# A change to a kernel

A Trainium2 kernel in Tile for eight cores. Each change is traced through the code before it is run; then its result is given, and at the end why.

## The inputs

From the reference program:

~~~python
kernel_name = 'mk_xattn_ffn_d1_seqx_r2_a49de9'
~~~

The reference program's inputs, by name, type and shape, before any split over the cores:

~~~text
x: bfloat16 [2, 2048, 512]
ctx_768: bfloat16 [2, 77, 384]
L0_xattn_Wq: bfloat16 [512, 512]
L0_xattn_Wk: bfloat16 [384, 512]
L0_xattn_Wv: bfloat16 [384, 512]
L0_xattn_Wo: bfloat16 [512, 512]
L0_xattn_bo: bfloat16 [512]
L0_ffn_gate_w: bfloat16 [8, 512]
L0_ffn_w1: bfloat16 [8, 512, 2048]
L0_ffn_w2: bfloat16 [8, 2048, 512]
~~~

## The kernel

This version passes the check below.

~~~python
import numpy as np
import ml_dtypes
import concourse.bass as bass
from concourse import mybir
DT = mybir.dt
BF = DT.bfloat16
F32 = DT.float32
I32 = DT.int32
U32 = DT.uint32
ACT = mybir.ActivationFunctionType
OP = mybir.AluOpType
AX = mybir.AxisListType
ALL8 = ("core_a", "core_b", "hbm")
G = [list(range(8))]
NB, T, D, H, DH, NE, F, NK, CK = 2, 2048, 512, 8, 64, 8, 2048, 77, 384
K = 512
EPS = 1e-5
BIG = 4096.0
STEPS = [2.0**19, 2.0**14, 2.0**9, 2.0**4, 1.0]
def input_shard_spec():
    return {
        "x": (None, ALL8, None),
        "L0_ffn_w1": (ALL8, None, None),
        "L0_ffn_w2": (ALL8, None, None),
    }
def _const_bf():
    p = np.arange(128)
    tri = (p[:, None] < p[None, :]).astype(np.float64)
    ones = np.ones((128, 128))
    iota = np.tile(p[None, :].astype(np.float64), (128, 1))
    sel = np.zeros((128, H, NK))
    for h in range(H):
        sel[h, h, :] = -1.0
    vals = np.zeros((128, 16, 2))
    vals[:, :, 0] = np.arange(16)[None, :]
    vals[:, :, 1] = p[:, None]
    parts = [tri, ones, iota, vals.reshape(128, -1)]
    offs = np.cumsum([0] + [q.shape[1] for q in parts])
    bf = ml_dtypes.bfloat16
    return np.eye(128).astype(bf), sel[:8].reshape(8, -1).astype(bf), np.concatenate(parts, 1).astype(bf), [int(o) for o in offs]
def _const_f32():
    rows = []
    for r, s in enumerate(STEPS):
        rows.append(np.arange(32) * s)
    for r, s in enumerate(STEPS):
        rows.append(np.full(32, s))
    return np.tile(np.concatenate(rows)[None, :], (128, 1)).astype(np.float32)
def drain(g, n=10**6):
    for _ in range(n):
        if next(g, StopIteration) is StopIteration:
            return False
    return True
def kernel(tc, ins, outs):
    nc = tc.nc
    x, ctx, out = ins["x"], ins["ctx_768"], outs[0]
    id_np, sel_np, cb_np, co = _const_bf()
    cf_np = _const_f32()
    id_d = nc.inline_tensor(id_np, name="idbf")
    sel_d = nc.inline_tensor(sel_np, name="selbf")
    cb_d = nc.inline_tensor(cb_np, name="cbf")
    cf_d = nc.inline_tensor(cf_np, name="cf32")
    agd = [nc.dram_tensor(f"agd{b}", [T, D], BF) for b in range(NB)]
    dns0 = nc.dram_tensor("dns0", [T, D], BF)
    dns1 = [nc.dram_tensor(f"dns1{h}", [T, D // 2], BF) for h in range(2)]
    ET = mybir.EngineType
    with (
        tc.sbuf_pool(name="cst", bufs=1) as cst,
        tc.sbuf_pool(name="wk", bufs=2) as wk,
        tc.psum_pool(name="pb", bufs=4) as pb,
        tc.psum_pool(name="pt", bufs=2) as pt,
        tc.psum_pool(name="ps", bufs=2) as ps,
        tc.manual_schedule(engines={ET.PE, ET.DVE, ET.Activation, ET.Pool, ET.SP}),
    ):
        V_, A_, P_, G_ = nc.vector, nc.scalar, nc.tensor, nc.gpsimd
        identt = cst.tile([128, 128], BF, name="identt")
        selt = cst.tile([128, H * NK], BF, name="selt")
        cb = cst.tile([128, cb_np.shape[1]], BF, name="cb")
        cf = cst.tile([128, cf_np.shape[1]], F32, name="cf")
        xt = cst.tile([128, NB, 2, D], BF, name="xt")
        ctx_t = cst.tile([NK, NB, CK], BF, name="ctx_t")
        wq = cst.tile([128, 4, D], BF, name="wq")
        wkk = cst.tile([128, 3, D], BF, name="wkk")
        wv = cst.tile([128, 3, D], BF, name="wv")
        wo = cst.tile([128, 4, D], BF, name="wo")
        bo = cst.tile([128, D], BF, name="bo")
        gw = cst.tile([NE, D], BF, name="gw")
        w1 = cst.tile([128, 4, F], BF, name="w1")
        w2 = cst.tile([128, 16, D], BF, name="w2")
        zt = cst.tile([128, 2, D], BF, name="zt")
        warm = cst.tile([128, 512], BF, name="warm")
        ident = identt[:]
        tri = cb[:, co[0] : co[1]]
        ones = cb[:, co[1] : co[2]]
        iota = cb[:, co[2] : co[3]]
        vals = cb[:, co[3] : co[4]].rearrange("p (c v) -> p c v", v=2)
        sel = selt[:].rearrange("p (h j) -> p h j", h=H)
        iot = [cf[:, r * 32 : (r + 1) * 32] for r in range(5)]
        V_.memset(warm[:], 0.0)
        mhalf = cst.tile([128, 2], F32, name="mhalf")
        mxz = cst.tile([128, NB, 2, 128], BF, name="mxz")
        row1 = cst.tile([128, 128], BF, name="row1")
        G_.memset(selt[:], 0.0)
        G_.memset(mhalf[:], -0.5)
        kbd = cst.tile([128, NB, 4, 2 * NK], BF, name="kbd")
        v1 = cst.tile([NK, NB, H, DH + 1], BF, name="v1")
        G_.memset(kbd[:], 0.0)
        G_.memset(mxz[:], 0.0)
        G_.memset(bo[:], 0.0)
        G_.memset(row1[:], 0.0)
        G_.memset(row1[0:1, :], 1.0)
        G_.memset(v1[:, :, :, DH : DH + 1], 1.0)
        nc.sync.dma_start(out=xt[:, 0], in_=x[0].rearrange("(t p) d -> p t d", p=128))
        nc.scalar.dma_start(out=identt[:], in_=id_d[:, :])
        nc.sync.dma_start(out=ctx_t[:], in_=ctx[:, :, :].rearrange("b j c -> j b c"))
        nc.scalar.dma_start(out=wkk[:], in_=ins["L0_xattn_Wk"][:, :].rearrange("(t p) f -> p t f", p=128))
        nc.sync.dma_start(out=wq[:], in_=ins["L0_xattn_Wq"][:, :].rearrange("(t p) f -> p t f", p=128))
        nc.scalar.dma_start(out=selt[0:8], in_=sel_d[:, :])
        nc.sync.dma_start(out=wv[:], in_=ins["L0_xattn_Wv"][:, :].rearrange("(t p) f -> p t f", p=128))
        nc.sync.dma_start(out=wo[:], in_=ins["L0_xattn_Wo"][:, :].rearrange("(t p) f -> p t f", p=128))
        nc.sync.dma_start(out=bo[0:1], in_=ins["L0_xattn_bo"][:].unsqueeze(0))
        nc.sync.dma_start(out=xt[:, 1], in_=x[1].rearrange("(t p) d -> p t d", p=128))
        nc.sync.dma_start(out=gw[:], in_=ins["L0_ffn_gate_w"][:, :])
        nc.sync.dma_start(out=cb[:], in_=cb_d[:, :])
        nc.sync.dma_start(out=cf[:], in_=cf_d[:, :])
        for q in range(4):
            nc.sync.dma_start(out=w1[:, q], in_=ins["L0_ffn_w1"][0, q * 128 : (q + 1) * 128, :])
        def warmup(n):
            pw = pb.tile([128, 512], F32, name="pw", tag="big")
            for _ in range(n):
                P_.matmul(pw[:], lhsT=warm[:, 0:128], rhs=warm[:], start=True, stop=True)
        ctxT = cst.tile([128, 3, NB, NK], BF, name="ctxT")
        def ctx_transposes():
            for b in range(NB):
                p_t = pt.tile([128, 3, 128], BF, name="p_t", tag="tr")
                for t in range(3):
                    P_.transpose(p_t[:, t, :NK], ctx_t[:, b, t * 128 : (t + 1) * 128], ident[:NK, :NK])
                A_.copy(ctxT[:, :, b], p_t[:, :, :NK])
        def k_proj():
            for i in range(4):
                pk = ps.tile([128, NB, NK], F32, name="pk", tag="s")
                for t in range(3):
                    P_.matmul(
                        pk[:].rearrange("p b j -> p (b j)"),
                        lhsT=wkk[:, t, i * 128 : (i + 1) * 128],
                        rhs=ctxT[:, t].rearrange("p b j -> p (b j)"),
                        start=t == 0,
                        stop=t == 2,
                    )
                V_.tensor_copy(kbd[0:64, :, i, 0:NK], pk[0:64])
                A_.copy(kbd[64:128, :, i, NK : 2 * NK], pk[64:128])
        def v_proj(b):
            pv = pb.tile([NK, D], F32, name="pv", tag="big")
            for t in range(3):
                P_.matmul(pv[:], lhsT=ctxT[:, t, b], rhs=wv[:, t], start=t == 0, stop=t == 2)
            A_.copy(v1[:, b, :, 0:DH], pv[:].rearrange("p (h d) -> p h d", h=H))
        gwT = cst.tile([128, 4, NE], BF, name="gwT")
        def gw_transposes():
            pg = pt.tile([128, 4, NE], BF, name="pg", tag="tr")
            for t in range(4):
                P_.transpose(pg[:, t], gw[:, t * 128 : (t + 1) * 128], ident[:NE, :NE])
            A_.copy(gwT[:], pg[:])
        x1 = cst.tile([128, NB, 2, D], F32, name="x1")
        def ln_stats(mv, rs, srcs):
            sts = []
            for src in srcs:
                st = wk.tile([128, 6], F32, name="st", bufs=4)
                V_.bn_stats(st[:], src)
                sts.append(st)
            for i, st in enumerate(sts):
                V_.bn_aggr(mv[:, i], st[:])
            V_.tensor_scalar(rs, mv[:, :, 1], EPS, None, op0=OP.add)
            G_.tensor_tensor(rs, rs, mhalf[:, : len(sts)], op=OP.pow)
        def transpose_to(dst, src, cp):
            p_t = pt.tile([128, 4, 128], BF, name="p_t4", tag="tr")
            for t in range(4):
                P_.transpose(p_t[:, t], src[:, t * 128 : (t + 1) * 128], ident)
            cp(dst, p_t[:])
        vcp, acp = V_.tensor_copy, A_.copy
        probs, xl2 = {}, {}
        def attention(b):
            mv = wk.tile([128, 2, 2], F32, name="mv")
            rs = wk.tile([128, 2], F32, name="rs")
            ln_stats(mv[:], rs[:], [xt[:, b, 0], xt[:, b, 1]])
            yield "stats"
            xlT = wk.tile([128, 4, 256], BF, name="xlT")
            xls = []
            for t in range(2):
                xl = wk.tile([128, D], BF, name="xl")
                V_.tensor_scalar(xl[:], xt[:, b, t], mv[:, t, 0:1], rs[:, t : t + 1], op0=OP.subtract, op1=OP.mult)
                xls.append(xl)
            yield "xl"
            for t in range(2):
                transpose_to(xlT[:, :, t * 128 : (t + 1) * 128], xls[t][:], acp if t == 0 or b == 1 else vcp)
            yield "xlT"
            qT = wk.tile([128, 4, 256], BF, name="qT")
            for i in range(4):
                pq = pb.tile([128, 256], F32, name="pq", tag="big")
                for t in range(4):
                    P_.matmul(pq[:], lhsT=wq[:, t, i * 128 : (i + 1) * 128], rhs=xlT[:, t], start=t == 0, stop=t == 3)
                (acp if i % 2 == 0 or b == 1 else vcp)(qT[:, i], pq[:])
            yield "q"
            mT = wk.tile([128, 256], BF, name="mT")
            p_m = pt.tile([128, 256], BF, name="p_m", tag="tr")
            mx = mxz[:, b]
            for t in range(2):
                for hf in range(2):
                    psm = pb.tile([128, 4, NK], F32, name="psm", tag="big")
                    for i in range(2):
                        P_.matmul(
                            psm[:, 2 * i : 2 * i + 2].rearrange("p a j -> p (a j)"),
                            lhsT=qT[:, 2 * hf + i, t * 128 : (t + 1) * 128],
                            rhs=kbd[:, b, 2 * hf + i],
                            start=True,
                            stop=True,
                        )
                    V_.tensor_reduce(mx[:, t, 4 * hf : 4 * hf + 4], psm[:], axis=AX.X, op=OP.max)
                yield f"max{t}"
            for t in range(2):
                P_.transpose(p_m[:, t * 128 : (t + 1) * 128], mx[:, t], ident)
            acp(mT[:], p_m[:])
            yield "mT"
            eT = []
            for i in range(4):
                pe_ = pb.tile([NK, 2, 256], F32, name="pe_", tag="big")
                for a in range(2):
                    P_.matmul(pe_[:, a], lhsT=kbd[:, b, i, a * NK : (a + 1) * NK], rhs=qT[:, i], start=True, stop=False)
                    P_.matmul(pe_[:, a], lhsT=sel[:, 2 * i + a], rhs=mT[:], start=False, stop=True)
                e = wk.tile([NK, 2, 256], BF, name="eT", bufs=4)
                A_.activation(e[:], pe_[:], ACT.Exp, scale=DH**-0.5)
                eT.append(e)
            yield "exp"
            at = wk.tile([128, 2, H, DH], BF, name="at", bufs=1)
            for hf in range(2):
                for t in range(2):
                    po = pb.tile([128, 4, DH + 1], F32, name="pav", tag="big")
                    for h in range(4):
                        hh = 4 * hf + h
                        P_.matmul(po[:, h], lhsT=eT[hh // 2][:, hh % 2, t * 128 : (t + 1) * 128], rhs=v1[:, b, hh], start=True, stop=True)
                    rc = wk.tile([128, 4], F32, name="rc", bufs=4)
                    V_.reciprocal(rc[:], po[:, :, DH])
                    V_.tensor_tensor(
                        at[:, t, 4 * hf : 4 * hf + 4],
                        po[:, :, 0:DH],
                        rc[:].unsqueeze(2).to_broadcast([128, 4, DH]),
                        op=OP.mult,
                    )
                    yield f"av{hf}{t}"
            aT = wk.tile([128, 4, 256], BF, name="aT", bufs=1)
            for t in range(2):
                transpose_to(aT[:, :, t * 128 : (t + 1) * 128], at[:, t].rearrange("p h d -> p (h d)"), acp)
                yield f"aT{t}"
            xl2[b] = wk.tile([128, 2, D], BF, name="xl2")
            mv = wk.tile([128, 2, 2], F32, name="mv2")
            rs = wk.tile([128, 2], F32, name="rs2")
            pys = []
            for t in range(2):
                py = pb.tile([128, D], F32, name="py", tag="big")
                P_.matmul(py[:], lhsT=ident, rhs=xt[:, b, t], start=True, stop=False)
                P_.matmul(py[:], lhsT=row1[:], rhs=bo[:], start=False, stop=False)
                pys.append(py)
            yield "py"
            for t in range(2):
                for i in range(4):
                    P_.matmul(pys[t][:], lhsT=aT[:, i, t * 128 : (t + 1) * 128], rhs=wo[:, i], start=False, stop=i == 3)
            yield "wo"
            nb = wk.tile([128, 1], F32, name="nb")
            for t in range(2):
                ln_stats(mv[:, t : t + 1], rs[:, t : t + 1], [pys[t][:]])
                yield f"st2{t}"
            V_.scalar_tensor_tensor(nb[:], mv[:, 0, 0:1], -1.0, rs[:, 0:1], op0=OP.mult, op1=OP.mult)
            A_.activation(xl2[b][:, 0], pys[0][:], ACT.Identity, bias=nb[:], scale=rs[:, 0:1])
            V_.tensor_scalar(xl2[b][:, 1], pys[1][:], mv[:, 1, 0:1], rs[:, 1:2], op0=OP.subtract, op1=OP.mult)
            yield "ln2"
            psc = ps.tile([128, 2, NE], F32, name="psc", tag="s")
            x2T = wk.tile([128, 4, 256], BF, name="x2T", bufs=1)
            for t in range(2):
                transpose_to(x2T[:, :, t * 128 : (t + 1) * 128], xl2[b][:, t], acp if t == 0 else vcp)
            yield "x2T"
            for t in range(2):
                for i in range(4):
                    P_.matmul(psc[:, t], lhsT=x2T[:, i, t * 128 : (t + 1) * 128], rhs=gwT[:, i], start=i == 0, stop=i == 3)
            yield "psc"
            m8 = wk.tile([128, 2], F32, name="m8")
            s8 = wk.tile([128, 2], F32, name="s8")
            e8 = wk.tile([128, 2, NE], F32, name="e8")
            V_.tensor_reduce(m8[:], psc[:], axis=AX.X, op=OP.max, negate=True)
            for t in range(2):
                A_.activation(e8[:, t], psc[:, t], ACT.Exp, bias=m8[:, t : t + 1], accum_out=s8[:, t : t + 1])
            V_.reciprocal(s8[:], s8[:])
            pp = wk.tile([128, NE, 2], F32, name="pp")
            V_.tensor_tensor(
                pp[:].rearrange("p e t -> p t e"), e8[:], s8[:].unsqueeze(2).to_broadcast([128, 2, NE]), op=OP.mult
            )
            probs[b] = pp
            yield "probs"
            for t in range(2):
                acp(x1[:, b, t], pys[t][:])
            yield "x1"
        V = {}
        def exchange(b):
            V[b] = cst.tile([128, 8, 2], F32, name=f"V{b}")
            with tc.collective(replica_groups=G, shared_outs=[V[b][:]], sems=1) as cc:
                inc = cc.remote_dma_broadcast_einops(V[b][:], probs[b][:], remote_sem=cc.sems[0], rearrange="R p S t -> S p R t")
                cc.wait_inc(cc.sems[0], inc, acquire=[V[b][:]])
            agv = agd[b][:, :].rearrange("(r t p) d -> p r t d", p=128, t=2)
            with tc.collective(replica_groups=G, shared_outs=[agv], sems=1) as cc:
                inc = cc.remote_dma_broadcast_einops(agv, xl2[b][:], remote_sem=cc.sems[0], repeat="R p t d -> S p R t d")
                cc.wait_inc(cc.sems[0], inc, acquire=[agv])
        idx, gate = {}, {}
        def topk(b):
            v = V[b][:].rearrange("p r t -> p (r t)")
            ki = wk.tile([128, 16], I32, name="ki")
            kf = wk.tile([128, 16], F32, name="kf")
            ws = wk.tile([128, 6, 32], F32, name="ws")
            V_.tensor_copy(ws[:, 0:5], cf[:, 160:320].rearrange("p (r c) -> p r c", r=5))
            V_.memset(ws[:, 0, 0:1], 0.0)
            V_.tensor_scalar(ki[:], v.bitcast(I32), 6, None, op0=OP.logical_shift_right)
            V_.tensor_copy(kf[:], ki[:])
            df = {}
            for r in range(1, 5):
                nt = 16 if r == 4 else 32
                df[r] = wk.tile([128, 16, 32], F32, name=f"df{r}", bufs=1)
                G_.tensor_tensor(
                    df[r][:, :, :nt],
                    kf[:].unsqueeze(2).to_broadcast([128, 16, nt]),
                    iot[r][:, :nt].unsqueeze(1).to_broadcast([128, 16, nt]),
                    op=OP.subtract,
                )
            vv = wk.tile([128, 16, 4], BF, name="vv")
            for r in range(5):
                nt = 16 if r == 4 else 32
                cmp = wk.tile([128, 16, 32], BF, name="cmp")
                if r == 0:
                    for c0 in (0, 8):
                        V_.tensor_tensor(
                            cmp[:, c0 : c0 + 8],
                            kf[:, c0 : c0 + 8].unsqueeze(2).to_broadcast([128, 8, 32]),
                            iot[0].unsqueeze(1).to_broadcast([128, 8, 32]),
                            op=OP.is_ge,
                        )
                    V_.tensor_copy(vv[:, :, 0:2], vals)
                    V_.tensor_copy(vv[:, :, 2], v)
                    V_.tensor_tensor(vv[:, :, 3], v, vv[:, :, 2], op=OP.subtract)
                else:
                    for c0 in (0, 8):
                        V_.tensor_scalar(
                            cmp[:, c0 : c0 + 8, :nt], df[r][:, c0 : c0 + 8, :nt], ws[:, r, 0:1], None, op0=OP.is_ge
                        )
                yield f"cmp{r}"
                pc = ps.tile([128, 32], F32, name="pc", tag="s")
                for j in range(16):
                    P_.matmul(pc[:, :nt], lhsT=ones, rhs=cmp[:, j, :nt], start=j == 0, stop=j == 15)
                jk = wk.tile([128, 32], F32, name="jk")
                V_.scalar_tensor_tensor(
                    jk[:, :nt], pc[:, :nt], float(K), ws[:, r, :nt], op0=OP.is_ge, op1=OP.mult, accum_out=ws[:, r + 1, 0:1]
                )
            th = ws[:, 5, 0:1]
            m = wk.tile([128, 2, 16], BF, name="m")
            V_.tensor_scalar(m[:, 0], kf[:], th, None, op0=OP.is_gt)
            V_.tensor_scalar(m[:, 1], kf[:], th, None, op0=OP.is_equal)
            cs = wk.tile([128, 2, 16], F32, name="cs")
            for a in range(2):
                V_.tensor_tensor_scan(cs[:, a], ones[:, :16], m[:, a], 0.0, op0=OP.mult, op1=OP.add)
            ce = wk.tile([128, 2, 16], BF, name="ce")
            V_.tensor_tensor(ce[:], cs[:], m[:], op=OP.subtract)
            ci = wk.tile([128, 1], BF, name="ci")
            V_.tensor_copy(ci[:], cs[:, 0, 15:16])
            yield "masks"
            pf = ps.tile([128, 33], F32, name="pf", tag="s")
            P_.matmul(pf[:, 0:32], lhsT=tri, rhs=m[:].rearrange("p a c -> p (a c)"), start=True, stop=False)
            P_.matmul(pf[:, 0:32], lhsT=ones, rhs=ce[:].rearrange("p a c -> p (a c)"), start=False, stop=True)
            P_.matmul(pf[:, 32:33], lhsT=ones, rhs=ci[:], start=True, stop=True)
            ng = wk.tile([128, 1], F32, name="ng")
            V_.tensor_scalar(ng[:], pf[:, 32:33], -BIG, None, op0=OP.add)
            sa = wk.tile([128, 16], F32, name="sa")
            sb_ = wk.tile([128, 16], F32, name="sb_")
            si = wk.tile([128, 16], I32, name="si")
            V_.scalar_tensor_tensor(sa[:], pf[:, 0:16], -BIG, m[:, 0], op0=OP.add, op1=OP.mult)
            V_.scalar_tensor_tensor(sb_[:], pf[:, 16:32], ng[:], m[:, 1], op0=OP.add, op1=OP.mult)
            V_.scalar_tensor_tensor(si[:], sa[:], BIG, sb_[:], op0=OP.add, op1=OP.add)
            sp = wk.tile([128, 16], I32, name="sp")
            s_t = wk.tile([128, 16], I32, name="s_t")
            spb = wk.tile([128, 16], BF, name="spb")
            stb = wk.tile([128, 16], BF, name="stb")
            V_.tensor_scalar(sp[:], si[:], 127, None, op0=OP.bitwise_and)
            V_.tensor_scalar(s_t[:], si[:], 7, None, op0=OP.logical_shift_right)
            V_.tensor_copy(spb[:], sp[:])
            V_.tensor_copy(stb[:], s_t[:])
            oht = wk.tile([128, 16, 4], BF, name="oht")
            V_.tensor_tensor(
                oht[:],
                iota[:, 0:4].unsqueeze(1).to_broadcast([128, 16, 4]),
                stb[:].unsqueeze(2).to_broadcast([128, 16, 4]),
                op=OP.is_equal,
            )
            rh = wk.tile([128, 16, 4, 4], BF, name="rh")
            V_.tensor_tensor(
                rh[:],
                oht[:].unsqueeze(2).to_broadcast([128, 16, 4, 4]),
                vv[:].unsqueeze(3).to_broadcast([128, 16, 4, 4]),
                op=OP.mult,
            )
            ohp = wk.tile([128, 128, 16], BF, name="ohp", bufs=1)
            for hf in range(2):
                V_.tensor_tensor(
                    ohp[:, :, hf * 8 : hf * 8 + 8],
                    iotm[:],
                    spb[:, hf * 8 : hf * 8 + 8].unsqueeze(1).to_broadcast([128, 128, 8]),
                    op=OP.is_equal,
                )
            yield "ohp"
            po = ps.tile([128, 4, 4], F32, name="po", tag="s")
            for c in range(16):
                P_.matmul(
                    po[:].rearrange("p v t -> p (v t)"),
                    lhsT=ohp[:, :, c],
                    rhs=rh[:, c].rearrange("p v t -> p (v t)"),
                    start=c == 0,
                    stop=c == 15,
                )
            os_ = wk.tile([128, 4, 4], F32, name="os_")
            V_.tensor_copy(os_[:], po[:])
            idx[b] = wk.tile([128, 4], U32, name="idx")
            gate[b] = wk.tile([128, 4], F32, name="gate")
            V_.scalar_tensor_tensor(idx[b][:], os_[:, 0], 128.0, os_[:, 1], op0=OP.mult, op1=OP.add)
            V_.tensor_tensor(gate[b][:], os_[:, 2], os_[:, 3], op=OP.add)
            yield "idx"
        iotm = cst.tile([128, 128, 8], BF, name="iotm")
        def make_iotm():
            V_.tensor_copy(iotm[:], iota.unsqueeze(2).to_broadcast([128, 128, 8]))
        xinT, xi = {}, {}
        def gather(b, ts=(0, 1, 2, 3)):
            if 0 in ts:
                xinT[b] = wk.tile([128, 4, K], BF, name="xinT")
            for t in ts:
                xi[b, t] = wk.tile([128, D], BF, name="xi", bufs=4)
                G_.indirect_dma_start(
                    out=xi[b, t][:],
                    out_offset=None,
                    in_=agd[b][:, :],
                    in_offset=bass.IndirectOffsetOnAxis(ap=idx[b][:, t : t + 1], axis=0),
                )
        def gather_T(b, t):
            transpose_to(xinT[b][:, :, t * 128 : (t + 1) * 128], xi[b, t][:], vcp)
        def ffn1_tile0(b, hT):
            for g4 in range(4):
                ph = pb.tile([128, 4, 128], F32, name="ph0", tag="big")
                for f in range(4):
                    for t in range(4):
                        P_.matmul(
                            ph[:, f],
                            lhsT=w1[:, t, (g4 * 4 + f) * 128 : (g4 * 4 + f + 1) * 128],
                            rhs=xinT[b][:, t, 0:128],
                            start=t == 0,
                            stop=t == 3,
                        )
                A_.activation(hT[:, g4 * 4 : g4 * 4 + 4, 0:128], ph[:], ACT.Gelu)
                yield "f0"
        def ffn1(b, hT, lo):
            n = K - lo
            for f in range(16):
                ph = pb.tile([128, K], F32, name="ph", tag="big")
                for t in range(4):
                    P_.matmul(ph[:, :n], lhsT=w1[:, t, f * 128 : (f + 1) * 128], rhs=xinT[b][:, t, lo:], start=t == 0, stop=t == 3)
                A_.activation(hT[:, f, lo:], ph[:, :n], ACT.Gelu)
                yield "f1"
        def scatter(dst, b, t, src):
            G_.indirect_dma_start(
                out=dst[:, :],
                out_offset=bass.IndirectOffsetOnAxis(ap=idx[b][:, t : t + 1], axis=0),
                in_=src,
                in_offset=None,
            )
        def ffn2(b, hT):
            for t in range(4):
                p2 = pb.tile([128, D], F32, name="p2", tag="big")
                for f in range(16):
                    P_.matmul(p2[:], lhsT=hT[:, f, t * 128 : (t + 1) * 128], rhs=w2[:, f], start=f == 0, stop=f == 15)
                    if f % 4 == 3:
                        yield "f2"
                ys = wk.tile([128, D], BF, name="ys", bufs=3)
                V_.tensor_scalar(ys[:], p2[:], gate[b][:, t : t + 1], None, op0=OP.mult)
                scatter(dns0, b, t, ys[:])
        HD = D // 2
        def ffn2_half(b, hT, h):
            for t in range(4):
                p2 = pb.tile([128, HD], F32, name="p2h", tag="big")
                for f in range(16):
                    P_.matmul(
                        p2[:],
                        lhsT=hT[:, f, t * 128 : (t + 1) * 128],
                        rhs=w2[:, f, h * HD : (h + 1) * HD],
                        start=f == 0,
                        stop=f == 15,
                    )
                ys = wk.tile([128, HD], BF, name="ysh", bufs=4)
                V_.tensor_scalar(ys[:], p2[:], gate[b][:, t : t + 1], None, op0=OP.mult)
                scatter(dns1[h], b, t, ys[:])
                yield "f2"
        big = cst.tile([128, 8, 2, D], BF, name="a2")
        alt = cst.tile([128, 8, 2, D], BF, name="al")
        a2 = {0: big[:]}
        a2h = big[:].rearrange("p r t d -> p (r t d)").rearrange("p (h r t d) -> p h r t d", h=2, r=8, t=2)
        alh = alt[:].rearrange("p r t d -> p (r t d)").rearrange("p (h r t d) -> p h r t d", h=2, r=8, t=2)
        fin = wk.tile([128, 2, D], BF, name="fin", bufs=1)
        finh = wk.tile([128, 2, 2, HD], BF, name="finh", bufs=1)
        def combine0_send():
            with tc.collective(replica_groups=G, shared_outs=[a2[0]], sems=1) as cc:
                inc = cc.remote_dma_broadcast_einops(
                    a2[0],
                    dns0[:, :],
                    remote_sem=cc.sems[0],
                    rearrange="R (S t p) d -> S p R t d",
                    sizes={"S": 8, "t": 2, "p": 128},
                )
                cc.wait_inc(cc.sems[0], inc, acquire=[a2[0]])
        def combine1_send(h):
            dv = dns1[h][:, :].rearrange("(s t p) d -> s t p d", s=8, t=2)
            with tc.collective(replica_groups=G, shared_outs=[a2h[:, h]], sems=2) as cc:
                for t in range(2):
                    inc = cc.remote_dma_broadcast_einops(
                        a2h[:, h, :, t], dv[:, t], remote_sem=cc.sems[t], rearrange="R S p d -> S p R d"
                    )
                for t in range(2):
                    cc.wait_inc(cc.sems[t], inc, acquire=[a2h[:, h, :, t]])
        def reduce0():
            xv = x1[:, 0].rearrange("p t d -> p (t d)")
            for r in range(7):
                V_.tensor_tensor(xv, xv, a2[0][:, r].rearrange("p t d -> p (t d)"), op=OP.add)
                yield "red"
            V_.tensor_tensor(
                fin[:].rearrange("p t d -> p (t d)"), xv, a2[0][:, 7].rearrange("p t d -> p (t d)"), op=OP.add
            )
            yield "fin"
        def reduce1(h, t):
            pr = pb.tile([128, HD], F32, name="pr", tag="big")
            for r in range(8):
                P_.matmul(pr[:], lhsT=ident, rhs=a2h[:, h, r, t], start=r == 0, stop=r == 7)
            V_.tensor_tensor(finh[:, h, t], pr[:], x1[:, 1, t, h * HD : (h + 1) * HD], op=OP.add)
        def finish0():
            with tc.collective(replica_groups=G, shared_outs=[alt[:]], sems=1) as cc:
                inc = cc.remote_dma_broadcast_einops(alt[:], fin[:], remote_sem=cc.sems[0], repeat="R p t d -> S p R t d")
                cc.wait_inc(cc.sems[0], inc, acquire=[alt[:]])
            nc.sync.dma_start(out=out[0].rearrange("(r t p) d -> p r t d", r=8, t=2), in_=alt[:])
        ov = out[1].rearrange("(r t p) (h d) -> p h r t d", r=8, t=2, h=2)
        def finish1(h, ts):
            with tc.collective(replica_groups=G, shared_outs=[alh[:, h]], sems=len(ts)) as cc:
                for k, t in enumerate(ts):
                    inc = cc.remote_dma_broadcast_einops(
                        alh[:, h, :, t], finh[:, h, t], remote_sem=cc.sems[k], repeat="R p d -> S p R d"
                    )
                for k, t in enumerate(ts):
                    cc.wait_inc(cc.sems[k], inc, acquire=[alh[:, h, :, t]])
            for t in ts:
                nc.sync.dma_start(out=ov[:, h, :, t], in_=alh[:, h, :, t])
        def until(g, name):
            for s in g:
                if s == name:
                    return
        a0, a1 = attention(0), attention(1)
        warmup(11)
        until(a0, "xl")
        ctx_transposes()
        until(a0, "xlT")
        k_proj()
        until(a0, "q")
        until(a0, "max0")
        warmup(2)
        until(a0, "max1")
        v_proj(0)
        gw_transposes()
        warmup(1)
        until(a0, "exp")
        until(a1, "stats")
        until(a1, "xl")
        until(a0, "aT1")
        until(a1, "xlT")
        until(a0, "wo")
        until(a0, "st21")
        until(a1, "q")
        until(a0, "probs")
        v_proj(1)
        until(a0, "x1")
        make_iotm()
        G_.memset(zt[:], 0.0)
        exchange(0)
        until(a1, "exp")
        t0 = topk(0)
        for _ in range(5):
            drain(t0, 1)
            drain(a1, 1)
        until(t0, "masks")
        until(a1, "aT1")
        until(t0, "ohp")
        until(a1, "wo")
        until(t0, "idx")
        gather(0, (0, 1))
        until(a1, "st21")
        gather(0, (2, 3))
        for q in range(4):
            nc.sync.dma_start(out=w2[:, q * 4 : (q + 1) * 4], in_=ins["L0_ffn_w2"][0, q * 512 : (q + 1) * 512, :].rearrange("(t p) d -> p t d", p=128))
        hT0 = wk.tile([128, 16, K], BF, name="hT")
        until(a1, "x2T")
        gather_T(0, 0)
        until(a1, "probs")
        until(a1, "x1")
        exchange(1)
        f0 = ffn1_tile0(0, hT0)
        drain(f0, 1)
        for t in range(1, 4):
            drain(f0, 1)
            gather_T(0, t)
        drain(f0)
        def zero0():
            V_.memset(zt[:, 0, 0:1], 0.0)
            nc.sync.dma_start(
                out=dns0[:, :].rearrange("(p s) d -> p s d", p=128),
                in_=zt[:, 0].unsqueeze(1).to_broadcast([128, 16, D]),
            )
        def zero1():
            V_.memset(zt[:, 1, 0:1], 0.0)
            for h in range(2):
                nc.sync.dma_start(
                    out=dns1[h][:, :].rearrange("(p s) d -> p (s d)", p=128).rearrange("p (s d) -> p s d", d=D),
                    in_=zt[:, 1].unsqueeze(1).to_broadcast([128, 8, D]),
                )
        def other():
            for _ in range(3):
                yield "w"
            for s in topk(1):
                yield "w"
                yield "w"
            gather(1)
            for _ in range(5):
                yield "w"
            for t in range(4):
                gather_T(1, t)
                yield "w"
            zero1()
        def ffn0():
            yield from ffn1(0, hT0, 128)
            yield from ffn2(0, hT0)
        zero0()
        o, f = other(), ffn0()
        while drain(o, 1):
            drain(f, 1)
        drain(f)
        combine0_send()
        hT1 = wk.tile([128, 16, K], BF, name="hT")
        drain(ffn1(1, hT1, 0))
        drain(reduce0())
        finish0()
        drain(ffn2_half(1, hT1, 0))
        combine1_send(0)
        drain(ffn2_half(1, hT1, 1))
        for t in range(2):
            reduce1(0, t)
        combine1_send(1)
        finish1(0, (0, 1))
        for t in range(2):
            reduce1(1, t)
        finish1(1, (0, 1))
~~~

## The check

Each version is built for the chip and then run in the instruction-level simulator with its race detector on. The run must end, and the outputs must be finite and agree with the reference within bounds. A version can fail by a data race, a semaphore race, a deadlock, NaN or inf, wrong values, a read of memory that it has not written, or a refusal by the build. The simulator fills memory that was never written with NaN and refuses most reads of bytes that still belong to an earlier tile. Tile gives a tile its slot at its first write; tiles of one tag take their slots in the order in which the code first writes them, while other ready work may be reordered; a deadlock over slots is found when the kernel is built.

## Change 1, to the kernel above

~~~diff
--- before.py
+++ after.py
@@ -2,6 +2,12 @@
 import ml_dtypes
 import concourse.bass as bass
 from concourse import mybir
+from concourse.libnrt import (
+    PhysicalAddress,
+    get_dma_mask_from_physical,
+    logical_to_physical_core_id,
+    physical_to_logical_core_id,
+)
 DT = mybir.dt
 BF = DT.bfloat16
 F32 = DT.float32
@@ -60,8 +66,7 @@
     cb_d = nc.inline_tensor(cb_np, name="cbf")
     cf_d = nc.inline_tensor(cf_np, name="cf32")
     agd = [nc.dram_tensor(f"agd{b}", [T, D], BF) for b in range(NB)]
-    dns0 = nc.dram_tensor("dns0", [T, D], BF)
-    dns1 = [nc.dram_tensor(f"dns1{h}", [T, D // 2], BF) for h in range(2)]
+    dns = [[nc.dram_tensor(f"dns{b}{h}", [T, D // 2], BF) for h in range(2)] for b in range(NB)]
     ET = mybir.EngineType
     with (
         tc.sbuf_pool(name="cst", bufs=1) as cst,
@@ -464,25 +469,19 @@
                     P_.matmul(ph[:, :n], lhsT=w1[:, t, f * 128 : (f + 1) * 128], rhs=xinT[b][:, t, lo:], start=t == 0, stop=t == 3)
                 A_.activation(hT[:, f, lo:], ph[:, :n], ACT.Gelu)
                 yield "f1"
-        def scatter(dst, b, t, src):
-            G_.indirect_dma_start(
-                out=dst[:, :],
+        HD = D // 2
+        scat = {}
+        def scatter(b, h, t, src):
+            si = G_.indirect_dma_start(
+                out=dns[b][h][:, :],
                 out_offset=bass.IndirectOffsetOnAxis(ap=idx[b][:, t : t + 1], axis=0),
                 in_=src,
                 in_offset=None,
-            )
-        def ffn2(b, hT):
-            for t in range(4):
-                p2 = pb.tile([128, D], F32, name="p2", tag="big")
-                for f in range(16):
-                    P_.matmul(p2[:], lhsT=hT[:, f, t * 128 : (t + 1) * 128], rhs=w2[:, f], start=f == 0, stop=f == 15)
-                    if f % 4 == 3:
-                        yield "f2"
-                ys = wk.tile([128, D], BF, name="ys", bufs=3)
-                V_.tensor_scalar(ys[:], p2[:], gate[b][:, t : t + 1], None, op0=OP.mult)
-                scatter(dns0, b, t, ys[:])
-        HD = D // 2
-        def ffn2_half(b, hT, h):
+            ).ins
+            for o in scat.setdefault((b, h), []):
+                tc.declare_no_dep(si, o, reason="an expert's selected tokens are distinct rows")
+            scat[b, h].append(si)
+        def ffn2(b, hT, h):
             for t in range(4):
                 p2 = pb.tile([128, HD], F32, name="p2h", tag="big")
                 for f in range(16):
@@ -493,64 +492,62 @@
                         start=f == 0,
                         stop=f == 15,
                     )
+                    if f % 8 == 7:
+                        yield "f2"
                 ys = wk.tile([128, HD], BF, name="ysh", bufs=4)
                 V_.tensor_scalar(ys[:], p2[:], gate[b][:, t : t + 1], None, op0=OP.mult)
-                scatter(dns1[h], b, t, ys[:])
-                yield "f2"
+                scatter(b, h, t, ys[:])
         big = cst.tile([128, 8, 2, D], BF, name="a2")
         alt = cst.tile([128, 8, 2, D], BF, name="al")
-        a2 = {0: big[:]}
         a2h = big[:].rearrange("p r t d -> p (r t d)").rearrange("p (h r t d) -> p h r t d", h=2, r=8, t=2)
         alh = alt[:].rearrange("p r t d -> p (r t d)").rearrange("p (h r t d) -> p h r t d", h=2, r=8, t=2)
-        fin = wk.tile([128, 2, D], BF, name="fin", bufs=1)
-        finh = wk.tile([128, 2, 2, HD], BF, name="finh", bufs=1)
-        def combine0_send():
-            with tc.collective(replica_groups=G, shared_outs=[a2[0]], sems=1) as cc:
+        finh = cst.tile([128, 2, 2, HD], BF, name="finh")
+        def send_dense(cc, sems, b, h, split):
+            dv = dns[b][h][:, :].rearrange("(s t p) d -> s t p d", s=8, t=2)
+            if split:
+                for t in range(2):
+                    inc = cc.remote_dma_broadcast_einops(
+                        a2h[:, h, :, t], dv[:, t], remote_sem=sems[t], rearrange="R S p d -> S p R d"
+                    )
+                for t in range(2):
+                    cc.wait_inc(sems[t], inc, acquire=[a2h[:, h, :, t]])
+            else:
                 inc = cc.remote_dma_broadcast_einops(
-                    a2[0],
-                    dns0[:, :],
-                    remote_sem=cc.sems[0],
+                    a2h[:, h],
+                    dns[b][h][:, :],
+                    remote_sem=sems[0],
                     rearrange="R (S t p) d -> S p R t d",
                     sizes={"S": 8, "t": 2, "p": 128},
                 )
-                cc.wait_inc(cc.sems[0], inc, acquire=[a2[0]])
-        def combine1_send(h):
-            dv = dns1[h][:, :].rearrange("(s t p) d -> s t p d", s=8, t=2)
-            with tc.collective(replica_groups=G, shared_outs=[a2h[:, h]], sems=2) as cc:
-                for t in range(2):
-                    inc = cc.remote_dma_broadcast_einops(
-                        a2h[:, h, :, t], dv[:, t], remote_sem=cc.sems[t], rearrange="R S p d -> S p R d"
-                    )
-                for t in range(2):
-                    cc.wait_inc(cc.sems[t], inc, acquire=[a2h[:, h, :, t]])
-        def reduce0():
-            xv = x1[:, 0].rearrange("p t d -> p (t d)")
+                cc.wait_inc(sems[0], inc, acquire=[a2h[:, h]])
+        def send_rank0(cc, sem, dst, src):
+            for arm in tc.SwitchCoreId([ET.Pool], n=128):
+                first = arm.logical - arm.logical % 8
+                phys = [logical_to_physical_core_id(first + r, arm.node_id_4, trn_type="TRN2") for r in range(8)]
+                pa = PhysicalAddress.from_phys(phys[0], node_id=arm.node_id_4)
+                cc.remote_dma(
+                    dst(arm.logical % 8),
+                    src,
+                    remote_sem=sem,
+                    pid=pa.pnc,
+                    routing_id=pa.rid,
+                    dma_engine_mask=get_dma_mask_from_physical(arm.pa.phys, phys[0]),
+                )
+                if arm.logical % 8 == 0:
+                    total = sum(bin(get_dma_mask_from_physical(p, phys[0])).count("1") for p in phys)
+                    cc.wait_inc(sem, total, acquire=[alt[:]])
+        def reduce_dve(b, h):
+            xv = x1[:, b, :, h * HD : (h + 1) * HD]
             for r in range(7):
-                V_.tensor_tensor(xv, xv, a2[0][:, r].rearrange("p t d -> p (t d)"), op=OP.add)
-                yield "red"
-            V_.tensor_tensor(
-                fin[:].rearrange("p t d -> p (t d)"), xv, a2[0][:, 7].rearrange("p t d -> p (t d)"), op=OP.add
-            )
-            yield "fin"
-        def reduce1(h, t):
+                V_.tensor_tensor(xv, xv, a2h[:, h, r], op=OP.add)
+            V_.tensor_tensor(finh[:, h], xv, a2h[:, h, 7], op=OP.add)
+        def reduce_pe(b, h, t):
             pr = pb.tile([128, HD], F32, name="pr", tag="big")
             for r in range(8):
                 P_.matmul(pr[:], lhsT=ident, rhs=a2h[:, h, r, t], start=r == 0, stop=r == 7)
-            V_.tensor_tensor(finh[:, h, t], pr[:], x1[:, 1, t, h * HD : (h + 1) * HD], op=OP.add)
-        def finish0():
-            with tc.collective(replica_groups=G, shared_outs=[alt[:]], sems=1) as cc:
-                inc = cc.remote_dma_broadcast_einops(alt[:], fin[:], remote_sem=cc.sems[0], repeat="R p t d -> S p R t d")
-                cc.wait_inc(cc.sems[0], inc, acquire=[alt[:]])
-            nc.sync.dma_start(out=out[0].rearrange("(r t p) d -> p r t d", r=8, t=2), in_=alt[:])
-        ov = out[1].rearrange("(r t p) (h d) -> p h r t d", r=8, t=2, h=2)
-        def finish1(h, ts):
-            with tc.collective(replica_groups=G, shared_outs=[alh[:, h]], sems=len(ts)) as cc:
-                for k, t in enumerate(ts):
-                    inc = cc.remote_dma_broadcast_einops(
-                        alh[:, h, :, t], finh[:, h, t], remote_sem=cc.sems[k], repeat="R p d -> S p R d"
-                    )
-                for k, t in enumerate(ts):
-                    cc.wait_inc(cc.sems[k], inc, acquire=[alh[:, h, :, t]])
+            V_.tensor_tensor(finh[:, h, t], pr[:], x1[:, b, t, h * HD : (h + 1) * HD], op=OP.add)
+        def write_out(b, h, ts):
+            ov = out[b].rearrange("(r t p) (h d) -> p h r t d", r=8, t=2, h=2)
             for t in ts:
                 nc.sync.dma_start(out=ov[:, h, :, t], in_=alh[:, h, :, t])
         def until(g, name):
@@ -611,18 +608,12 @@
             drain(f0, 1)
             gather_T(0, t)
         drain(f0)
-        def zero0():
-            V_.memset(zt[:, 0, 0:1], 0.0)
-            nc.sync.dma_start(
-                out=dns0[:, :].rearrange("(p s) d -> p s d", p=128),
-                in_=zt[:, 0].unsqueeze(1).to_broadcast([128, 16, D]),
-            )
-        def zero1():
-            V_.memset(zt[:, 1, 0:1], 0.0)
+        def zero(b):
+            V_.memset(zt[:, b, 0:1], 0.0)
             for h in range(2):
                 nc.sync.dma_start(
-                    out=dns1[h][:, :].rearrange("(p s) d -> p (s d)", p=128).rearrange("p (s d) -> p s d", d=D),
-                    in_=zt[:, 1].unsqueeze(1).to_broadcast([128, 8, D]),
+                    out=dns[b][h][:, :].rearrange("(p s) d -> p (s d)", p=128).rearrange("p (s d) -> p s d", d=D),
+                    in_=zt[:, b].unsqueeze(1).to_broadcast([128, 8, D]),
                 )
         def other():
             for _ in range(3):
@@ -636,27 +627,48 @@
             for t in range(4):
                 gather_T(1, t)
                 yield "w"
-            zero1()
-        def ffn0():
-            yield from ffn1(0, hT0, 128)
-            yield from ffn2(0, hT0)
-        zero0()
-        o, f = other(), ffn0()
-        while drain(o, 1):
-            drain(f, 1)
-        drain(f)
-        combine0_send()
+            zero(1)
+        zero(0)
+        o, f = other(), ffn1(0, hT0, 128)
+        more = True
+        while more:
+            more = drain(f, 1)
+            drain(o, 1)
         hT1 = wk.tile([128, 16, K], BF, name="hT")
-        drain(ffn1(1, hT1, 0))
-        drain(reduce0())
-        finish0()
-        drain(ffn2_half(1, hT1, 0))
-        combine1_send(0)
-        drain(ffn2_half(1, hT1, 1))
-        for t in range(2):
-            reduce1(0, t)
-        combine1_send(1)
-        finish1(0, (0, 1))
-        for t in range(2):
-            reduce1(1, t)
-        finish1(1, (0, 1))
+        with tc.collective(replica_groups=G, shared_outs=[big[:], alt[:]], sems=5) as cc:
+            s = cc.sems
+            passed = cc.remote_sem_update_broadcast(s[4], release=[finh[:]]).ins
+            f = ffn2(0, hT0, 0)
+            while drain(f, 1):
+                drain(o, 1)
+            send_dense(cc, s[0:1], 0, 0, False)
+            f = ffn2(0, hT0, 1)
+            while drain(f, 1):
+                drain(o, 1)
+            drain(o)
+            send_dense(cc, s[1:2], 0, 1, False)
+            f = ffn1(1, hT1, 0)
+            reduce_dve(0, 0)
+            send_rank0(cc, s[2], lambda r: alh[:, 0, r], finh[:, 0])
+            write_out(0, 0, (0, 1))
+            reduce_dve(0, 1)
+            send_rank0(cc, s[3], lambda r: alh[:, 1, r], finh[:, 1])
+            write_out(0, 1, (0, 1))
+            cc.wait_inc(s[4], passed.remote_sem_inc(), acquire=[finh[:]])
+            drain(f)
+        with tc.collective(replica_groups=G, shared_outs=[big[:], alt[:]], sems=7) as cc:
+            s = cc.sems
+            passed = cc.remote_sem_update_broadcast(s[6], release=[finh[:]]).ins
+            drain(ffn2(1, hT1, 0))
+            send_dense(cc, s[0:1], 1, 0, False)
+            drain(ffn2(1, hT1, 1))
+            for t in range(2):
+                reduce_pe(1, 0, t)
+            send_dense(cc, s[1:3], 1, 1, True)
+            send_rank0(cc, s[3], lambda r: alh[:, 0, r], finh[:, 0])
+            write_out(1, 0, (0, 1))
+            for t in range(2):
+                reduce_pe(1, 1, t)
+                send_rank0(cc, s[4 + t], lambda r: alh[:, 1, r, t], finh[:, 1, t])
+                write_out(1, 1, (t,))
+            cc.wait_inc(s[6], passed.remote_sem_inc(), acquire=[finh[:]])
~~~

### Trace

1. Hunks in order.
 - Imports: four core-id helpers.
 - DRAM: `dns0`/`dns1` become `dns[b][h]`, each [2048, 256] BF.
 - `scatter`: indexed by (b, h), with `declare_no_dep` between scatters of one pair.
 - `ffn2`: halves only, tags `big` and `ysh`; tag `ys` goes.
 - `fin` goes; `finh` moves to `cst`.
 - `send_dense` replaces both combine sends; `send_rank0` replaces the output broadcasts, with its wait only on rank 0.
 - `reduce_dve`, `reduce_pe`, `write_out`, `zero(b)`: reshaped by half.
 - Tail: two collectives, with 5 and 7 semaphores, each carrying an all-rank signal.

2. Space. `ys` gave 3 x 1024 bytes and `fin` 2048 bytes per partition. `finh` keeps 2048 bytes in another pool. SBUF shrinks. No PSUM tag is added: `p2h` is 256 fp32 = 1 KiB, inside one bank, under the existing `big`.

3. `zero(b)`. For dns[b][h], "(p s) d" gives 16 x 256 = 4096 elements per partition, viewed as 8 x 512. The source `zt[:, b]` broadcast is [128, 8, 512]. `G_.memset(zt[:], 0.0)` wrote both halves earlier. Every row is zeroed before use: `zero(0)` precedes the ffn loops, and `zero(1)` is the tail of `other()`.

4. Does `other()` finish before batch 1 is needed? Its yields are 3 + 8 x 2 + 5 + 4 = 28. The first loop runs `drain(o, 1)` 17 times (16 yields of ffn1 and the stop). `ffn2(0, hT0, 0)` yields 4 x 2 = 8, reaching 25. Resume 20 issues `gather(1)`, so it enters the Pool stream before the first `send_dense`. Resumes 25 to 28 run `gather_T`, and the next ffn2 supplies them. `drain(o)` then guarantees the end, `zero(1)` included, before `ffn1(1, hT1, 0)` starts. `idx[1]`, `gate[1]` and all four columns of `xinT[1]` are written by then.

5. Is `ffn1(1)` lost? `f = ffn1(1, hT1, 0)` only creates the generator; `drain(f)` at the end of the first collective emits all 16 trips. `ffn2(1, hT1, 0)` follows, so `hT1` is complete in code order. `hT` has the pool's two slots, so hT0 and hT1 coexist.

6. Scatters without mutual edges: can two write one row? Selected slots come from the prefix counts in `pf`, one token per slot, so the 512 indices of a batch are distinct. The Trainium skill's DMA page warns of repeated indices within one DMA and of accumulating DMAs; these are plain writes to distinct rows. Is zeroing still ordered before scatters 2 to 4? Scatter 1 keeps its wait for the zero DMA, and Pool's later scatters issue after that wait, so the zeroing has landed. The reader `dns[b][h][:, :]` in `send_dense` needs all four scatters; `declare_no_dep` names only scatter pairs, so no printed line drops the reader's edges.

7. `send_dense`, unsplit: source [2048, 256] as (S 8, t 2, p 128) d; destination `a2h[:, h]` is [128, 8, 2, 256]. The shapes agree. The two h halves are disjoint 8 KiB spans per partition of `big`. Split: `dv[:, t]` is [8, 128, 256] and the destination is [128, 8, 256]. `sems[0]` or `sems[0..1]` are distinct slices: s[0], s[1] in collective one; s[0], then s[1:3] in collective two. s[2], s[3], s[4] serve the rest of collective one; s[3], s[4], s[5], s[6] serve the rest of collective two. Within one collective no semaphore has two phases.

8. Can a peer overwrite `a2h` or `alt` before this core's reads? Both are in `shared_outs` of the second collective, opened after `reduce_dve` and `write_out` of batch 0. Its entry covers those readers. Inside a collective each half is written once per sender.

9. `send_rank0`. Rank r writes `alh[:, 0, r]` ([128, 2, 256]) from `finh[:, 0]`, the same shape; in the last pair `alh[:, 1, r, t]` and `finh[:, 1, t]` are [128, 256]. The eight r slots cover the half. Rank 0 waits for `total`, the sum of the mask popcounts of all eight senders, itself included, using the same mask function each sender passes. One wait per semaphore in each collective, met only when every engine has counted.

10. Can the signal waits hang? `passed` is issued at the start of each collective, before any wait inside it, by every rank; `wait_inc(s[4], ...)` and `wait_inc(s[6], ...)` come last. Its release of `finh` needs earlier uses of finh: none in the first collective; in the second, the batch 0 writes and sends, and the count that `cc.wait_inc(s[4], ..., acquire=[finh[:]])` announces. No cycle appears.

11. `reduce_dve` accumulates in x1 (F32) slices, 7 adds, then writes finh with the eighth: the same order of adds per element as before. `reduce_pe` keeps start at r 0 and stop at r 7 in one bank. The x1 half and the finh half match by h.

12. What do ranks 1 to 7 write out? `write_out` stands outside the arms, while only rank 0 receives into `alt`. Elsewhere `nc.sync.dma_start(out=ov[:, h, :, t], in_=alh[:, h, :, t])` copies bytes that nothing wrote, which the simulator holds as NaN. Nothing computes on them; they reach only those ranks' `out`. Whether the comparison takes every rank's copy, and whether a plain DMA of such bytes is refused, is decided outside the printed lines. On rank 0 the copy is complete and follows the Pool wait that acquires `alt`.

13. Weighing. No ordering, count or shape fault was found. The riskiest new access is the output read of `alh` on ranks other than 0. For rank 0 it is closed by `cc.wait_inc(sem, total, acquire=[alt[:]])`; for the others no line closes it, and it matters only if their output or that read is checked. If it did, NaN in the output would come first. The forecast is a pass, with that reservation.

Verdict before the run: it passes the check (chance of passing: 58 in 100).

### Result

The version read memory that it had not written, or went out of bounds.

~~~text
concourse.bass_interp.WorkerFailure: Worker process crashed during simulation: 4 (exit code 1)
Worker 4 raised RuntimeError: Attempt to read data for sbuf tensor al_163 (id: 32) accessed memory that's uninitialized
~~~

## Why change 1 failed

Another version passed the same check. Against the failing version:

~~~diff
--- before.py
+++ after.py
@@ -502,6 +502,7 @@
         a2h = big[:].rearrange("p r t d -> p (r t d)").rearrange("p (h r t d) -> p h r t d", h=2, r=8, t=2)
         alh = alt[:].rearrange("p r t d -> p (r t d)").rearrange("p (h r t d) -> p h r t d", h=2, r=8, t=2)
         finh = cst.tile([128, 2, 2, HD], BF, name="finh")
+        G_.memset(alt[:], 0.0)
         def send_dense(cc, sems, b, h, split):
             dv = dns[b][h][:, :].rearrange("(s t p) d -> s t p d", s=8, t=2)
             if split:
~~~

The message names `al_163`, the tile `alt` (name "al"), read uninitialized on worker 4. `send_rank0` delivers every rank's `finh` only to rank 0: the target is `phys[0]`, and `cc.wait_inc(sem, total, acquire=[alt[:]])` sits under `if arm.logical % 8 == 0`. `write_out` stands outside the arms, so every core runs `nc.sync.dma_start(out=ov[:, h, :, t], in_=alh[:, h, :, t])`. On cores 1 to 7 nothing ever writes `alt`, and the simulator refuses the DMA's read. The first such call is likely `write_out(0, 0, (0, 1))`; the message gives no instruction. The deciding rule, that such a DMA's read of unwritten bytes is refused, comes from the stated check and the message.

In the original kernel the same output DMA was protected by `remote_dma_broadcast_einops(..., repeat=...)`, which filled `alt` on all eight cores.

The repair's `G_.memset(alt[:], 0.0)` gives those bytes a value on every core. It makes the read defined but sends cores 1 to 7 no results: they write zeros where nothing arrives. Since that version passes, their copies evidently do not decide the comparison. On a chip the read would not fault by any printed rule; those cores would write stale SBUF bytes to their own `out`. Whether that output matters is not settled by the code, so harm is unclear.

The trace in hindsight. Step 12 found the place and then left it open: "whether a plain DMA of such bytes is refused, is decided outside the printed lines". The check states that a version fails by "a read of memory that it has not written", so the DMA is itself the failure, whatever the comparison takes. "Nothing computes on them" was irrelevant. The unconditional `write_out` beside the `% 8 == 0` arm, with no earlier writer of `alt`, showed it before the run. Step 13 repeated the error by making it matter only "if their output or that read is checked", and wrongly expected NaN in the output first.

Step 12's rank 0 order is also loose: `wait_inc` runs no Pool wait; it makes later reads of `alt` wait for the count. Step 10 likewise treated `wait_inc` as a blocking instruction. Step 4's "the next ffn2 supplies them" is off by one: resume 25 already falls in the first `ffn2`, and the next supplies 26 to 28; its conclusion stands.

To carry over. When a broadcast is replaced by a send to one core, list on every other core each remaining read of the receive buffer and its local writer; a DMA's read of unwritten SBUF bytes fails here even if that core's output is ignored.
